# Two transformer layers with attention and mixture-of-experts feed-forward blocks

A Trainium2 kernel in raw Bass, and a series of changes to it. Each change is traced through the code, then its result is given.

The kernel runs two layers over 1024 tokens in four sequences, each with 16 attention heads and a mixture of experts. SP loads weights, ACT takes a high part of each and the vector engine the remainder, and PE forms each product from three matmuls in PSUM. Layer 0 runs 20 ReLU-squared units over all tokens. Layer 1 sorts its token rows by expert into 15 slots of 256 rows in `sorted_d`, which is zeroed first; the GpSimd queue scatters the rows, gathers each slot's weights, and fetches each token's two results from `outputs_d`. The five instruction streams are ordered only by counted waits on named semaphores.

## The inputs

The reference program's inputs, by name, type and shape:

~~~text
L0_attn_x: float32 [4, 256, 256]
L0_attn_w_qkv: float32 [256, 6144]
L0_attn_w_gates: float32 [256, 16]
L0_attn_w_out: float32 [2048, 256]
L0_ffn_router_weight: float32 [16, 256]
L0_ffn_e_bias: float32 [16]
L0_ffn_w_up: float32 [16, 256, 128]
L0_ffn_w_down: float32 [16, 128, 256]
L0_ffn_shared_up: float32 [256, 512]
L0_ffn_shared_down: float32 [512, 256]
L1_attn_Wq: float32 [2048, 256]
L1_attn_Wk: float32 [2048, 256]
L1_attn_Wv: float32 [2048, 256]
L1_attn_Wo: float32 [256, 2048]
L1_ffn_router_w: float32 [8, 256]
L1_ffn_gate_w: float32 [8, 704, 256]
L1_ffn_up_w: float32 [8, 704, 256]
L1_ffn_down_w: float32 [8, 256, 704]
~~~

## The kernel

This version passes the check below. Parts that the changes do not touch are left out, as marked.

~~~python
from contextlib import ExitStack
import concourse.bass as bass
from concourse import mybir
F32 = mybir.dt.float32
F32R = mybir.dt.float32r
U32 = mybir.dt.uint32
ALU = mybir.AluOpType
ACT = mybir.ActivationFunctionType
X_AXIS = mybir.AxisListType.X
P = 128
D = 256
KC = D // P
SEQS = 4
TILES = 8
TOK = TILES * P
HALF = TOK // 2
HEADS = 16
PAIRS = HEADS // 2
E0, SHARED, E1 = 16, 4, 8
UNITS = E0 + SHARED
FULL, TAIL = 5, 64
CH = FULL + 1
ROWS = 2 * P
SLOTS = 2 * TOK // ROWS + E1 - 1
JOBS = CH // 2
JOB_COLS = [2 * KC * 2 * P] * (JOBS - 1) + [KC * 2 * P + KC * P]
JOB_AT = [sum(JOB_COLS[:k]) for k in range(JOBS)]
GU = FULL * KC * 2 * P + KC * P
CAP = 50.0
SCALE = float(P) ** -0.5
CLIP = 1024.0
NEG = -1e30
EPS = 1e-5
def bass_two_layers(nc, x_d, const_d, alibi_d, qk_d, v_d, o_d, router_d, up_d, down_d, gu_d, down1_d,
                    route_d, sorted_d, outputs_d, out_d):
    with ExitStack() as ctx:
        def sb(name, shape, dt=F32):
            return ctx.enter_context(nc.sbuf_tensor(name, shape, dt))
        def sem(name):
            return ctx.enter_context(nc.semaphore(name))
# ... lines 41 to 123 left out
        sig = sb("sig", [P, TILES, 32])
        coef = sb("coef", [P, TILES, UNITS])
        small = sb("small", [P, 8, 32])
        selected = small[:, 0:2, :].rearrange("p a b -> p (a b)")
        weight = small[:, 2, 0:2 * TILES].rearrange("p (c t) -> p c t", c=2)
        groups = sb("groups", [P, TILES, 4])
        choice = sb("choice", [P, TILES, 16])
        rank = sb("rank", [P, TILES, 16])
        per_tile = sb("per_tile", [P, 2, TILES])
# ... lines 133 to 136 left out
        psum = ctx.enter_context(nc.psum_tensor("psum", [P, 8, 512], F32))
        proj_bank, score_bank, prt_bank, z_bank = (0, 1), (2, 3), (4, 5), (6, 7)
        up_bank, down_bank = (0, 1, 2, 3), (4, 5, 6, 7)
        x_loaded, const_loaded = [sem(f"x_loaded{i}") for i in range(2)], sem("const_loaded")
        router_loaded = sem("router_loaded")
        qk_loaded = [sem(f"qk_loaded{s}") for s in range(2)]
        alibi_loaded = [sem(f"alibi_loaded{s}") for s in range(2)]
        v_loaded, o_loaded = sem("v_loaded"), sem("o_loaded")
        up_loaded = [sem(f"up_loaded{s}") for s in range(2)]
        down_loaded = [sem(f"down_loaded{s}") for s in range(2)]
        gu_loaded, down1_loaded = [sem(f"gu_loaded{k}") for k in range(JOBS)], sem("down1_loaded")
        route_loaded, zeros_set, zeros_stored = sem("route_loaded"), sem("zeros_set"), sem("zeros_stored")
        selection_ready, placed, placed_read = sem("selection_ready"), sem("placed"), sem("placed_read")
        rows_ready, sorted_rows = sem("rows_ready"), sem("sorted_rows")
        xs_loaded = [sem(f"xs_loaded{s}") for s in range(2)]
        xs_turned, xs_hi, xs_split = sem("xs_turned"), sem("xs_hi"), sem("xs_split")
        y_copied, y_stored = sem("y_copied"), [sem(f"y_stored{s}") for s in range(2)]
        y_loaded = [[sem(f"y_loaded{choice}_{t}") for t in range(TILES)] for choice in range(2)]
        qk_w_hi, qk_w_split = sem("qk_w_hi"), sem("qk_w_split")
        v_w_hi, v_w_split = sem("v_w_hi"), sem("v_w_split")
        o_w_hi, o_w_split = sem("o_w_hi"), sem("o_w_split")
        up_w_hi, up_w_split = sem("up_w_hi"), sem("up_w_split")
        down_w_hi, down_w_split = sem("down_w_hi"), sem("down_w_split")
        gu_w_hi, gu_w_split = sem("gu_w_hi"), sem("gu_w_split")
        down1_w_hi, down1_w_split = sem("down1_w_hi"), sem("down1_w_split")
        router_hi, router_split = sem("router_hi"), sem("router_split")
        dve_chain = sem("dve_chain")
        var_ready, std_ready = sem("var_ready"), sem("std_ready")
        xn_ready, xn_turned, xn_hi, xn_split = sem("xn_ready"), sem("xn_turned"), sem("xn_hi"), sem("xn_split")
        logits_done, logits_copied, logits_exp = sem("logits_done"), sem("logits_copied"), sem("logits_exp")
        qk_done, qk_copied = sem("qk_done"), sem("qk_copied")
        v_done, v_copied = sem("v_done"), sem("v_copied")
        o_done, o_added = sem("o_done"), sem("o_added")
# ... lines 170 to 174 left out
        z_done, z_hi, z_split = sem("z_done"), sem("z_hi"), sem("z_split")
        up_done, relu_done, square_done, hid_hi, hid_split = (sem("up_done"), sem("relu_done"), sem("square_done"),
                                                              sem("hid_hi"), sem("hid_split"))
        down_done, y_added = sem("down_done"), sem("y_added")
        gu_done, silu_done, mul_done, hid1_hi, hid1_split = (sem("gu_done"), sem("silu_done"), sem("mul_done"),
# ... lines 180 to 182 left out
        stored = sem("stored")
        last_jobs = [(u, 2 * half + i) for half in range(2) for u in (UNITS - 2, UNITS - 1) for i in range(2)]
        block = ctx.enter_context(nc.Block())
        @block.sync
        def _(sp):
# ... lines 188 to 191 left out
            for L in range(2):
                W = 32 if L == 0 else E1
                def load_qk(h, s):
                    sp.dma_start(qk_raw[:, s, :], qk_d[L][h]).then_inc(qk_loaded[s], 16)
                def load_v(p):
                    sp.dma_start(v_raw[:, :], v_d[L][p]).then_inc(v_loaded, 16)
                def load_o(p):
                    sp.dma_start(o_raw[:, :], o_d[L][p]).then_inc(o_loaded, 16)
                def load_alibi(h, s):
                    sp.dma_start(alibi[:, s, :], alibi_d[h]).then_inc(alibi_loaded[s], 16)
# ... lines 202 to 206 left out
                load_v(0)
                load_qk(1, 1)
                if L == 1:
                    sp.wait_ge(o_w_split, PAIRS)
                    load_alibi(0, 0)
                    load_alibi(1, 1)
                load_o(0)
                if L == 0:
                    for u in range(2):
                        sp.dma_start(up_raw[:, u, :], up_d[u]).then_inc(up_loaded[u], 16)
                        sp.dma_start(down_raw[:, u, :], down_d[u]).then_inc(down_loaded[u], 16)
                    sp.dma_start(gu_raw[:, TILES * D:TILES * D + 2 * P + 16], route_d).then_inc(route_loaded, 16)
                    sp.wait_ge(zeros_set, 1)
                    with sp.Fori(0, SLOTS * 2) as i:
                        sp.dma_start(sorted_d[bass.ds(i * P, P), :], zeros).then_inc(zeros_stored, 16)
                    for i in range(2):
                        at_row = (SLOTS - 1) * ROWS + i * P
                        sp.dma_start(outputs_d[at_row:at_row + P, :], zeros).then_inc(zeros_stored, 16)
                def next_pair(p, first=False):
                    sp.wait_ge(qk_w_split, 2 * p + (L * HEADS + 1))
                    load_qk(2 * p + 2, 0)
                    sp.wait_ge(v_w_split, p + (L * PAIRS + 1))
                    load_v(p + 1)
                    sp.wait_ge(qk_w_split, 2 * p + (L * HEADS + 2))
                    load_qk(2 * p + 3, 1)
                    if not first:
                        sp.wait_ge(o_w_split, p + L * PAIRS)
                        load_o(p)
                    if L == 1:
                        sp.wait_ge(max_ready, 16 * p + 8)
                        load_alibi(2 * p + 2, 0)
                        sp.wait_ge(max_ready, 16 * p + 16)
                        load_alibi(2 * p + 3, 1)
# ... lines 240 to 244 left out
                if L == 0:
                    with sp.Fori(0, UNITS // 2 - 1) as i:
                        for s in range(2):
                            sp.wait_ge(up_w_split, 2 * i + (s + 1))
                            sp.dma_start(up_raw[:, s, :], up_d[2 * i + (2 + s)]).then_inc(up_loaded[s], 16)
                            sp.wait_ge(down_w_split, 2 * i + (s + 1))
                            sp.dma_start(down_raw[:, s, :], down_d[2 * i + (2 + s)]).then_inc(down_loaded[s], 16)
                else:
                    def load_rows(s, parity):
                        for i in range(2):
                            sp.dma_start(xs[:, parity, i, :],
                                         sorted_d[bass.ds(s * ROWS + i * P, P), :]).then_inc(xs_loaded[parity], 16)
                    def store_outputs(s, parity):
                        sp.wait_ge(y_copied, s + 1)
# ... lines 259 to 279 left out
        def _(pe):
            def product(out, w, x, first, last):
                nc.tensor.matmul(out, w[1], x[0], start=first, stop=False)
                nc.tensor.matmul(out, w[0], x[1], start=False, stop=False)
                return nc.tensor.matmul(out, w[0], x[0], start=False, stop=last)
            def xn_half(kc, half):
                return tuple(xn_t[:, i, kc, half * HALF:(half + 1) * HALF] for i in range(2))
            def xn_tile(kc, t):
                return tuple(xn_t[:, i, kc, t * P:(t + 1) * P] for i in range(2))
# ... lines 289 to 297 left out
            def router(L, half):
                W = 32 if L == 0 else E1
# ... lines 300 to 438 left out
            def attend_last(L):
                for b in range(SEQS):
                    attend(L * HEADS + HEADS - 1, L * PAIRS + PAIRS - 1, 1, b, False)
            def up(u, s, first):
                pe.wait_ge(up_w_split, u + 1)
                for half in range(2):
                    if not first:
                        pe.wait_ge(relu_done, 2 * u + (half - 3))
                    for kc in range(KC):
                        w = tuple(up_w[:, s, i, kc, :] for i in range(2))
                        last = product(psum[:, up_bank[2 * s + half], :], w, xn_half(kc, half), kc == 0, kc == KC - 1)
                    last.then_inc(up_done, 1)
            def down_two(u, s, j, n, first):
                pe.wait_ge(hid_split, 2 * u + (j // 2 + 1))
                if not first:
                    pe.wait_ge(y_added, n - 3)
                for i in range(2):
                    t = 2 * j + i
                    h = tuple(h0_p[:, s, k, t * P:(t + 1) * P] for k in range(2))
                    last = product(psum[:, down_bank[n % 4 if isinstance(n, int) else j], i * D:(i + 1) * D],
                                   h, (down_w[:, s, 0, :], down_w[:, s, 1, :]), True, True)
                last.then_inc(down_done, 1)
            def down(u, s, first):
                pe.wait_ge(down_w_split, u + 1)
                for j in range(4):
                    down_two(u, s, j, 4 * u + j, first)
# ... lines 465 to 475 left out
            def gate_up(s, parity, k):
                n = JOBS * s + k
                bank = 2 * ((JOBS * parity + k) % 2)
                if k == 0:
                    pe.wait_ge(xs_split, s + 1)
                pe.wait_ge(gu_w_split, n + 1)
                if not (isinstance(s, int) and JOBS * s + k < 2):
                    pe.wait_ge(mul_done, n - 1)
                for c in (2 * k, 2 * k + 1):
                    parts_of = 2 if c < FULL else 1
                    for g in range(parts_of):
                        for kc in range(KC):
                            col = c * KC * 2 * P + kc * parts_of * P + g * P
                            last = product(psum[:, up_bank[bank + c % 2], g * ROWS:(g + 1) * ROWS],
                                           (gu_w[:, 0, col:col + P], gu_w[:, 1, col:col + P]),
                                           (xs_t[:, parity, 0, kc, :], xs_t[:, parity, 1, kc, :]),
                                           kc == 0, kc == KC - 1)
                last.then_inc(gu_done, 1)
# ... lines 494 to 510 left out
            for L in range(2):
# ... lines 512 to 524 left out
                if L == 0:
                    up(0, 0, True)
                    attend_last(L)
                    pe.wait_ge(scores_read, 4 * HEADS)
                    up(1, 1, True)
                    project_out(L, PAIRS - 1, (relu_done, 1))
                    down(0, 0, True)
                    pe.wait_ge(o_added, 4 * PAIRS)
                    up(2, 0, False)
                    down(1, 1, False)
                    with pe.Fori(1, UNITS // 2 - 1) as i:
                        up(2 * i + 1, 1, False)
                        down(2 * i, 0, False)
                        up(2 * i + 2, 0, False)
                        down(2 * i + 1, 1, False)
                    up(UNITS - 1, 1, False)
                    pe.wait_ge(down_w_split, UNITS)
                    for n, (u, j) in enumerate(last_jobs):
                        down_two(u, u % 2, j, 4 * (UNITS - 2) + n, False)
                else:
                    gate_up(0, 0, 0)
                    attend_last(L)
                    gate_up(0, 0, 1)
                    project_out(L, PAIRS - 1, (mul_done, 1))
                    turn_rows(1, 1, 7)
                    pe.wait_ge(o_added, 8 * PAIRS)
                    gate_up(0, 0, 2)
                    pe.wait_ge(pad_zero, 2)
                    slot(1, 1)
                    with pe.Fori(1, (SLOTS - 1) // 2) as i:
                        slot(2 * i, 0)
                        slot(2 * i + 1, 1)
                    for k in range(JOBS):
                        gate_up(SLOTS - 1, 0, k)
                    down1(SLOTS - 2, 1)
                    down1(SLOTS - 1, 0, last_down_w)
        @block.scalar
        def _(act):
            def hi_part(dst, src):
                return nc.scalar.activation(dst, src, ACT.Copy)
            def split_router(L):
                W = 32 if L == 0 else E1
                act.wait_ge(router_loaded, 16 * (L + 1))
                if L == 1:
                    act.wait_ge(logits_done, 1)
                hi_part(router_w[:, 0, :, 0:W], router_raw[:, :, 0:W]).then_inc(router_hi, 1)
            def split_qk(L, p, s, old):
                head = 2 * p + (L * HEADS + s)
                act.wait_ge(qk_loaded[s], 16 * p + 16 * (L * PAIRS + 1))
                if old:
                    act.wait_ge(qk_done, 4 * head - 4)
                hi_part(qk_w[:, s, 0, :, :].rearrange("p a b -> p (a b)"), qk_raw[:, s, :]).then_inc(qk_w_hi, 1)
            def split_v(L, p, old):
                pair = p + L * PAIRS
                act.wait_ge(v_loaded, 16 * pair + 16)
                if old:
                    act.wait_ge(v_done, 4 * pair)
                hi_part(v_w[:, 0, :, :].rearrange("p a b -> p (a b)"), v_raw[:, :]).then_inc(v_w_hi, 1)
            def split_o(L, p, old):
                pair = p + L * PAIRS
                act.wait_ge(o_loaded, 16 * pair + 16)
                if old:
                    act.wait_ge(o_done, 4 * pair)
                hi_part(o_w[:, 0, :, :].rearrange("p a b -> p (a b)"), o_raw[:, :]).then_inc(o_w_hi, 1)
            def split_up(u, s, old):
                act.wait_ge(up_loaded[s], 8 * u + (16 - 8 * s))
                if old:
                    act.wait_ge(up_done, 2 * u - 2)
                hi_part(up_w[:, s, 0, :, :].rearrange("p a b -> p (a b)"), up_raw[:, s, :]).then_inc(up_w_hi, 1)
            def split_down(u, s, old):
                act.wait_ge(down_loaded[s], 8 * u + (16 - 8 * s))
                if old:
                    act.wait_ge(down_done, 4 * u - 4)
                hi_part(down_w[:, s, 0, :], down_raw[:, s, :]).then_inc(down_w_hi, 1)
            def split_gu(s, k):
                act.wait_ge(gu_loaded[k], 16 * s + 16)
                if not (isinstance(s, int) and s == 0):
                    act.wait_ge(gu_done, JOBS * s + (k - JOBS + 1))
                cols = slice(JOB_AT[k], JOB_AT[k] + JOB_COLS[k])
                hi_part(gu_w[:, 0, cols], gu_raw[:, cols]).then_inc(gu_w_hi, 1)
            def split_down1(s, weights=down1_w):
                act.wait_ge(down1_loaded, 16 * s + 16)
                if isinstance(s, int) and s == SLOTS - 1:
                    act.wait_ge(gu_done, JOBS * s + 2)
                elif not (isinstance(s, int) and s == 0):
                    act.wait_ge(down1_done, s)
                hi_part(weights[:, 0, :, :].rearrange("p a b -> p (a b)"), down1_raw[:, :]).then_inc(down1_w_hi, 1)
            def take_rows(s, parity, bank):
                act.wait_ge(xs_turned, s + 1)
                hi_part(xs_t[:, parity, 0, :, :].rearrange("p c r -> p (c r)"), psum[:, bank, :]).then_inc(xs_hi, 1)
            def copy_turned(head, b):
                act.wait_ge(turned, 4 * head + (b + 1))
                nc.scalar.activation(pr_t[:, b, :], psum[:, prt_bank[b % 2], 0:3 * P],
                                     ACT.Copy).then_inc(turned_copied, 1)
            def softcap(head):
                for b in range(SEQS):
                    act.wait_ge(scores_done, 4 * head + (b + 1))
                    nc.scalar.activation(sc[:, b, :], psum[:, score_bank[b % 2], 0:3 * P], ACT.Tanh,
                                         scale=SCALE / CAP).then_inc(scores_read, 1)
# ... lines 624 to 636 left out
            def take_z(head, pair, s, old):
                for j in range(2):
                    act.wait_ge(z_done, 2 * head + (j + 1))
                    if old and s == 0 and j == 0:
                        act.wait_ge(o_done, 4 * pair)
                    hi_part(z_p[:, s, 0, j * HALF:(j + 1) * HALF], psum[:, z_bank[j], :]).then_inc(z_hi, 1)
            def copy_v(pair, j):
                act.wait_ge(v_done, 4 * pair + (j + 1))
                nc.scalar.activation(v_sb[:, 2 * j:2 * j + 2, :].rearrange("p a b -> p (a b)"),
                                     psum[:, proj_bank[j % 2], :], ACT.Copy).then_inc(v_copied, 1)
# ... lines 647 to 660 left out
                def weights1():
                    if not last:
                        split_qk(L, p + 1, 1, True)
                        split_v(L, p + 1, True)
# ... lines 665 to 692 left out
                    split_up(0, 0, False)
                    split_up(1, 1, False)
                if L == 1 and last:
                    for k in range(1, JOBS):
                        split_gu(0, k)
                take_z(2 * pair, pair, 0, not first)
                if last:
                    split_o(L, p, True)
                if L == 1 and last:
                    take_rows(0, 0, score_bank[0])
                if not last:
                    copy_qk(2 * pair + 2, 0, turning=2 * pair + 1)
                else:
                    for b in range(SEQS):
                        copy_turned(2 * pair + 1, b)
            def hidden(u, s):
                for half in range(2):
                    act.wait_ge(up_done, 2 * u + (half + 1))
                    nc.scalar.activation(hid[:, half, :], psum[:, up_bank[2 * s + half], :],
                                         ACT.Relu).then_inc(relu_done, 1)
                for half in range(2):
                    act.wait_ge(relu_done, 2 * u + (half + 1))
                    nc.scalar.activation(hid[:, half, :], hid[:, half, :], ACT.Square).then_inc(square_done, 1)
                for half in range(2):
                    act.wait_ge(square_done, 2 * u + (half + 1))
                    hi_part(h0_p[:, s, 0, half * HALF:(half + 1) * HALF], hid[:, half, :]).then_inc(hid_hi, 1)
            def unit(u, s, up_old, down_old, more=True):
                if more:
                    split_up(u + 1, 1 - s, up_old)
                act.wait_ge(hid_split, 2 * u)
                hidden(u, s)
                split_down(u, s, down_old)
            def silu(s, parity, k):
                n, at = JOBS * s + k, (JOBS * parity + k) % 2
                act.wait_ge(gu_done, n + 1)
                if not (isinstance(s, int) and JOBS * s + k < 2):
                    act.wait_ge(mul_done, n - 1)
                nc.scalar.activation(gate1[:, at, :, :], psum[:, 2 * at:2 * at + 2, 0:ROWS],
                                     ACT.Silu).then_inc(silu_done, 1)
            def take_hidden(s, parity, k):
                act.wait_ge(mul_done, JOBS * s + (k + 1))
                at = (JOBS * parity + k) % 2
                if k < JOBS - 1:
                    last = hi_part(h1_p[:, parity, 0, 2 * k:2 * k + 2, :], hid1[:, at, :, :])
                else:
                    hi_part(h1_p[:, parity, 0, 2 * k, :], hid1[:, at, 0, :])
                    last = hi_part(h1_p[0:TAIL, parity, 0, FULL, :], hid1[0:TAIL, at, 1, :])
                last.then_inc(hid1_hi, 1)
            def copy_outputs(s, parity):
# ... lines 742 to 770 left out
            for L in range(2):
# ... lines 772 to 797 left out
                if L == 0:
# ... lines 799 to 801 left out
                    unit(1, 1, True, False)
                    with act.Fori(1, UNITS // 2 - 1) as i:
                        unit(2 * i, 0, True, True)
                        unit(2 * i + 1, 1, True, True)
                    unit(UNITS - 2, 0, True, True)
                    unit(UNITS - 1, 1, True, True, more=False)
                else:
                    silu(0, 0, 0)
# ... lines 810 to 819 left out
                    slot(1, 1)
                    with act.Fori(1, (SLOTS - 1) // 2) as i:
                        slot(2 * i, 0)
                        slot(2 * i + 1, 1)
                    last_slot(SLOTS - 1)
        @block.gpsimd
        def _(pool):
            def mask(head, b):
                pool.wait_ge(scores_read, 4 * head + (b + 1))
                blocks = sc[:, b, :].rearrange("p (c k) -> p c k", c=3)[:, 0:3:2, :]
                nc.gpsimd.tensor_tensor(blocks, blocks, future.unsqueeze(1).to_broadcast([P, 2, P]),
                                        ALU.add).then_inc(masked, 1)
            nc.gpsimd.memset(zeros, 0.0).then_inc(zeros_set, 1)
            pool.wait_ge(const_loaded, 16)
            with pool.Fori(0, HEADS) as head:
                for b in range(SEQS):
                    mask(head, b)
            pool.wait_ge(rows_ready, 1)
            pool.wait_ge(zeros_stored, 16 * 2 * (SLOTS + 1))
            pool.wait_ge(xn_ready, 2 * TILES)
            for t in range(TILES):
                for choice_no in range(2):
                    nc.gpsimd.indirect_dma_start(sorted_d, bass.IndirectOffsetOnAxis(token_row[:, choice_no, t:t + 1], 0),
                                                 xn[1][:, t, :], None).then_inc(sorted_rows, 16)
                    pool.wait_ge(sorted_rows, 32 * t + (16 * choice_no + 16))
            def gather_gu(s):
                for k in range(JOBS):
                    if s > 0:
                        pool.wait_ge(gu_w_split, JOBS * (s - 1) + k + 1)
                    nc.gpsimd.indirect_dma_start(gu_raw[:, JOB_AT[k]:JOB_AT[k] + JOB_COLS[k]], None, gu_d[k],
                                                 bass.IndirectOffsetOnAxis(weight_row[:, s:s + 1], 0)
                                                 ).then_inc(gu_loaded[k], 16)
            def gather_down(s):
                if s > 0:
                    pool.wait_ge(down1_w_split, s)
                nc.gpsimd.indirect_dma_start(down1_raw[:, :], None, down1_d,
                                             bass.IndirectOffsetOnAxis(weight_row[:, s:s + 1], 0)
                                             ).then_inc(down1_loaded, 16)
            gather_gu(0)
            gather_down(0)
            pool.wait_ge(qk_done, 8 * HEADS)
            for parity in range(2):
                nc.gpsimd.memset(h1_p[TAIL:P, parity, :, FULL, :].bitcast(F32), 0.0).then_inc(pad_zero, 1)
            gather_gu(1)
            for s in range(2, SLOTS):
                gather_gu(s)
                gather_down(s - 1)
            gather_down(SLOTS - 1)
            for choice_no in (1, 0):
                for parity in range(2):
                    before = SLOTS - choice_no
                    pool.wait_ge(y_stored[parity], 32 * ((before + 1 - parity) // 2))
                for t in range(TILES):
                    nc.gpsimd.indirect_dma_start(y_back[:, t, choice_no, :], None, outputs_d,
                                                 bass.IndirectOffsetOnAxis(token_row[:, choice_no, t:t + 1], 0)
                                                 ).then_inc(y_loaded[choice_no][t], 16)
        @block.vector
        def _(dve):
            links = [0]
            def link(ins):
                links[0] += 1
                ins.then_inc(dve_chain, 1)
                dve.wait_ge(dve_chain, links[0])
            def lo_part(dst, src, hi):
                return nc.vector.tensor_tensor(dst, src, hi.bitcast(F32), ALU.subtract)
            def split_router(L):
                W = 32 if L == 0 else E1
                dve.wait_ge(router_hi, L + 1)
                lo_part(router_w[:, 1, :, 0:W], router_raw[:, :, 0:W], router_w[:, 0, :, 0:W]).then_inc(router_split, 1)
            def split_qk(L, p, s):
                head = 2 * p + (L * HEADS + s)
                dve.wait_ge(qk_w_hi, head + 1)
                lo_part(qk_w[:, s, 1, :, :].rearrange("p a b -> p (a b)"), qk_raw[:, s, :],
                        qk_w[:, s, 0, :, :].rearrange("p a b -> p (a b)")).then_inc(qk_w_split, 1)
            def split_v(L, p):
                dve.wait_ge(v_w_hi, p + (L * PAIRS + 1))
                lo_part(v_w[:, 1, :, :].rearrange("p a b -> p (a b)"), v_raw[:, :],
                        v_w[:, 0, :, :].rearrange("p a b -> p (a b)")).then_inc(v_w_split, 1)
            def split_o(L, p):
                dve.wait_ge(o_w_hi, p + (L * PAIRS + 1))
                lo_part(o_w[:, 1, :, :].rearrange("p a b -> p (a b)"), o_raw[:, :],
                        o_w[:, 0, :, :].rearrange("p a b -> p (a b)")).then_inc(o_w_split, 1)
            def split_up(u, s):
                dve.wait_ge(up_w_hi, u + 1)
                lo_part(up_w[:, s, 1, :, :].rearrange("p a b -> p (a b)"), up_raw[:, s, :],
                        up_w[:, s, 0, :, :].rearrange("p a b -> p (a b)")).then_inc(up_w_split, 1)
            def split_down(u, s):
                dve.wait_ge(down_w_hi, u + 1)
                lo_part(down_w[:, s, 1, :], down_raw[:, s, :], down_w[:, s, 0, :]).then_inc(down_w_split, 1)
            def split_gu(s, k):
                dve.wait_ge(gu_w_hi, JOBS * s + (k + 1))
                cols = slice(JOB_AT[k], JOB_AT[k] + JOB_COLS[k])
                lo_part(gu_w[:, 1, cols], gu_raw[:, cols], gu_w[:, 0, cols]).then_inc(gu_w_split, 1)
            def split_down1(s, weights=down1_w):
                dve.wait_ge(down1_w_hi, s + 1)
                lo_part(weights[:, 1, :, :].rearrange("p a b -> p (a b)"), down1_raw[:, :],
                        weights[:, 0, :, :].rearrange("p a b -> p (a b)")).then_inc(down1_w_split, 1)
            def take_rows(s, parity, bank):
                dve.wait_ge(xs_hi, s + 1)
                lo_part(xs_t[:, parity, 1, :, :].rearrange("p c r -> p (c r)"), psum[:, bank, :],
                        xs_t[:, parity, 0, :, :].rearrange("p c r -> p (c r)")).then_inc(xs_split, 1)
            def variances(L, half):
# ... lines 922 to 924 left out
                for t in tiles:
                    if L == 1 and t % 2 == 0:
                        dve.wait_ge(y_added, 4 * (UNITS - 2) + last_jobs.index((UNITS - 1, t // 2)) + 1)
                    last = nc.vector.bn_stats(stats[:, t, :], x_sb[:, t, :])
                link(last)
# ... lines 930 to 964 left out
            def router_scores(L):
                W = 32 if L == 0 else E1
# ... lines 967 to 969 left out
                if L == 0:
                    nc.vector.memset(coef[:, :, E0:UNITS], 1.0).then_inc(logits_copied, 1)
                    dve.wait_ge(logits_exp, 1)
                    link(nc.vector.tensor_scalar(sig[:, :, :], sig[:, :, :], 1.0, None, ALU.add))
# ... lines 974 to 984 left out
            def choose0_groups():
# ... lines 986 to 1002 left out
                link(nc.vector.tensor_scalar(groups[:, :, :], rank[:, :, 0:4], 2.0, None, ALU.is_lt))
                by_group = choice[:, :, :].rearrange("p t (g e) -> p t g e", e=4)
                link(nc.vector.tensor_tensor(by_group, by_group,
                                             groups[:, :, :].unsqueeze(3).to_broadcast([P, TILES, 4, 4]), ALU.mult))
            def choose0_rank(t):
                rank_of(choice[:, t:t + 4, :], E0, 4, beats, ties, tri16, rank[:, t:t + 4, :])
            def choose0_weights():
                prob = sig[:, :, 0:E0]
                link(nc.vector.tensor_scalar(rank[:, :, :], rank[:, :, :], 2.0, None, ALU.is_lt))
                link(nc.vector.tensor_tensor(rank[:, :, :], rank[:, :, :], prob, ALU.mult))
                link(nc.vector.tensor_reduce(per_tile[:, 0, :], rank[:, :, :], X_AXIS, ALU.add))
                link(nc.vector.tensor_scalar(per_tile[:, 0, :], per_tile[:, 0, :], 1e-20, None, ALU.add))
                link(nc.vector.reciprocal(per_tile[:, 1, :], per_tile[:, 0, :]))
                link(nc.vector.tensor_tensor(coef[:, :, 0:E0], rank[:, :, :],
                                             per_tile[:, 1, :].unsqueeze(2).to_broadcast([P, TILES, E0]), ALU.mult))
            def choose1():
                rank_of(sig[:, :, 0:E1], E1, TILES, beats1, ties1, tri8, rank[:, :, 0:E1])
                chosen = selected.rearrange("p (t e) -> p t e", e=E1)
                nc.vector.tensor_scalar(chosen, rank[:, :, 0:E1], 2.0, None, ALU.is_lt).then_inc(selection_ready, 1)
                dve.wait_ge(selection_ready, 1)
                link(nc.vector.tensor_tensor(coef[:, :, 0:E1], chosen, sig[:, :, 0:E1], ALU.mult))
            def read_places():
                dve.wait_ge(placed, 1)
                n = TILES * E1
                dve.wait_ge(zeros_stored, 16 * 2 * (SLOTS + 1))
                nc.vector.tensor_copy(position, psum[:, score_bank[1], 0:n])
                nc.vector.tensor_copy(count, psum[:, score_bank[1], n:n + E1]).then_inc(placed_read, 1)
                dve.wait_ge(placed_read, 1)
            def choose_rows():
                link(nc.vector.tensor_scalar(used, count, 0.5, None, ALU.is_gt))
                for k in range(1, TOK // ROWS):
                    link(nc.vector.scalar_tensor_tensor(out=used, in0=count, scalar=float(k * ROWS) + 0.5, in1=used,
                                                        op0=ALU.is_gt, op1=ALU.add))
                square = by_expert.rearrange("p (i j) -> p i j", i=E1)
                link(nc.vector.tensor_tensor(square, tri8, used.unsqueeze(1).to_broadcast([P, E1, E1]), ALU.mult))
                link(nc.vector.tensor_reduce(start, square, X_AXIS, ALU.add))
                nc.vector.tensor_tensor(end_slot, start, used, ALU.add)
                by_tile = row_of.rearrange("p (t e) -> p t e", e=E1)
                link(nc.vector.scalar_tensor_tensor(out=by_tile, in0=start.unsqueeze(1).to_broadcast([P, TILES, E1]),
                                                    scalar=float(ROWS), in1=position.rearrange("p (t e) -> p t e", e=E1),
                                                    op0=ALU.mult, op1=ALU.add))
                link(nc.vector.scalar_tensor_tensor(out=mark, in0=row_of, scalar=1.0, in1=selected,
# ... lines 1045 to 1050 left out
                nc.vector.tensor_scalar(token_row[:, 1, :], both_marks, -1.0, 0.0, ALU.add, ALU.max)
                for choice_no, compare in enumerate((ALU.is_equal, ALU.is_lt)):
                    link(nc.vector.tensor_tensor(by_tile, marks, first_mark.unsqueeze(2).to_broadcast([P, TILES, E1]),
                                                 compare))
                    link(nc.vector.tensor_tensor(by_tile, by_tile, coef[:, :, 0:E1], ALU.mult))
                    link(nc.vector.tensor_reduce(weight[:, choice_no, :], by_tile, X_AXIS, ALU.add))
                ends = past.rearrange("p (s e) -> p s e", e=E1 - 1)
                link(nc.vector.tensor_tensor(ends, slot_number.unsqueeze(2).to_broadcast([P, SLOTS, E1 - 1]),
                                             end_slot[:, 0:E1 - 1].unsqueeze(1).to_broadcast([P, SLOTS, E1 - 1]),
                                             ALU.is_ge))
                link(nc.vector.tensor_reduce(expert_of, ends, X_AXIS, ALU.add))
                nc.vector.scalar_tensor_tensor(out=weight_row[:, 0:SLOTS], in0=expert_of, scalar=float(P),
                                               in1=own_row.to_broadcast([P, SLOTS]), op0=ALU.mult,
                                               op1=ALU.add).then_inc(rows_ready, 1)
            def clip_scores(head):
                for b in range(SEQS):
                    dve.wait_ge(scores_done, 4 * head + (b + 1))
                    nc.vector.tensor_scalar(sc[:, b, :], psum[:, score_bank[b % 2], 0:3 * P], -CLIP / SCALE,
                                            CLIP / SCALE, ALU.max, ALU.min).then_inc(scores_read, 1)
# ... lines 1070 to 1091 left out
                def gate_at(b):
                    return sig[:, 2 * b:2 * b + 2, bass.ds(2 * p + (E0 + s), 1)].rearrange("p a b -> p (a b)")
                def add(j):
                    if adding is not None:
                        add_out(adding, j)
# ... lines 1097 to 1116 left out
            def add_out(pair, j):
                dve.wait_ge(o_done, 4 * pair + (j + 1))
                x2 = x_sb[:, 2 * j:2 * j + 2, :].rearrange("p a b -> p (a b)")
                nc.vector.tensor_tensor(x2, psum[:, proj_bank[j % 2], :], x2, ALU.add).then_inc(o_added, 1)
# ... lines 1121 to 1173 left out
            def hidden_lo(u, s):
                for half in range(2):
                    dve.wait_ge(hid_hi, 2 * u + (half + 1))
                    cols = slice(half * HALF, (half + 1) * HALF)
                    lo_part(h0_p[:, s, 1, cols], hid[:, half, :], h0_p[:, s, 0, cols]).then_inc(hid_split, 1)
            def add_two(u, j, n):
                dve.wait_ge(down_done, n + 1)
# ... lines 1181 to 1192 left out
            def add_unit(u):
                for j in range(4):
                    add_two(u, j, 4 * u + j)
# ... lines 1196 to 1201 left out
            def multiply(s, parity, k):
                n, at = JOBS * s + k, (JOBS * parity + k) % 2
                dve.wait_ge(silu_done, n + 1)
                if not (isinstance(s, int) and JOBS * s + k < 2):
                    dve.wait_ge(hid1_split, n - 1)
                if k < JOBS - 1:
                    last = nc.vector.tensor_tensor(hid1[:, at, :, :], gate1[:, at, :, :],
                                                   psum[:, 2 * at:2 * at + 2, ROWS:2 * ROWS], ALU.mult)
                else:
                    nc.vector.tensor_tensor(hid1[:, at, 0, :], gate1[:, at, 0, :], psum[:, 2 * at, ROWS:2 * ROWS],
                                            ALU.mult)
                    last = nc.vector.tensor_tensor(hid1[0:TAIL, at, 1, :], gate1[0:TAIL, at, 1, :],
                                                   psum[TAIL:2 * TAIL, 2 * at + 1, 0:ROWS], ALU.mult)
                last.then_inc(mul_done, 1)
            def take_hidden(s, parity, k):
                dve.wait_ge(hid1_hi, JOBS * s + (k + 1))
                at = (JOBS * parity + k) % 2
                if k < JOBS - 1:
                    last = lo_part(h1_p[:, parity, 1, 2 * k:2 * k + 2, :], hid1[:, at, :, :],
                                   h1_p[:, parity, 0, 2 * k:2 * k + 2, :])
                else:
                    lo_part(h1_p[:, parity, 1, 2 * k, :], hid1[:, at, 0, :], h1_p[:, parity, 0, 2 * k, :])
                    last = lo_part(h1_p[0:TAIL, parity, 1, FULL, :], hid1[0:TAIL, at, 1, :],
                                   h1_p[0:TAIL, parity, 0, FULL, :])
                last.then_inc(hid1_split, 1)
# ... lines 1227 to 1233 left out
                split_gu(s + 1, 1)
                take_hidden(s, parity, 1)
                split_down1(s)
                multiply(s, parity, 2)
                split_gu(s + 1, 2)
            def last_slot(s):
                multiply(s, 0, 0)
                take_hidden(s - 1, 1, 2)
                multiply(s, 0, 1)
                take_hidden(s, 0, 0)
                split_down1(s, last_down_w)
                take_hidden(s, 0, 1)
                multiply(s, 0, 2)
                take_hidden(s, 0, 2)
            def add_choice(choice_no, t):
                dve.wait_ge(y_loaded[choice_no][t], 16)
                if choice_no == 0:
                    dve.wait_ge(final, t + 1)
                nc.vector.scalar_tensor_tensor(out=x_sb[:, t, :], in0=y_back[:, t, choice_no, :],
                                               scalar=weight[:, choice_no, t:t + 1], in1=x_sb[:, t, :],
                                               op0=ALU.mult, op1=ALU.add).then_inc(final, 1)
            for L in range(2):
                variances(L, 0)
                normalise_x(L, 0)
                if L == 1:
                    for n in range(4, 8):
                        add_two(*last_jobs[n], 4 * (UNITS - 2) + n)
                variances(L, 1)
                split_qk(L, 0, 0)
                split_xn(L, 0)
                normalise_x(L, 1)
# ... lines 1265 to 1276 left out
                def add_last_out():
                    for j in range(4):
                        add_out(L * PAIRS + PAIRS - 1, j)
# ... lines 1280 to 1315 left out
def kernel(L0_attn_x, L0_attn_w_qkv, L0_attn_w_gates, L0_attn_w_out, L0_ffn_router_weight, L0_ffn_e_bias,
# ... lines 1317 to 1321 left out
    def a(v):
        return np.asarray(v)
    def chunks(w):
        return w.reshape(KC, P, -1).transpose(1, 0, 2)
# ... lines 1326 to 1331 left out
    HD = HEADS * P
# ... lines 1333 to 1341 left out
    def inner(w):
        w = w.transpose(0, 2, 1).reshape(E1, KC, P, -1).transpose(0, 2, 1, 3)
        return w[..., 0:wide].reshape(E1, P, KC, FULL, P).transpose(0, 1, 3, 2, 4), w[..., wide:]
# ... lines 1345 to 1351 left out
    def before(n):
        return np.broadcast_to(np.tril(np.ones((n, n), np.float32), -1).reshape(1, n * n), (P, n * n))
# ... lines 1354 to 1368 left out
    def give(name, array):
        arrays[name] = np.ascontiguousarray(array)
        return nc.dram_tensor(name, arrays[name].shape, F32, kind="ExternalInput").ap()
# ... lines 1372 to 1380 left out
    sorted_d = nc.dram_tensor("sorted_rows", (SLOTS * ROWS, D), F32, kind="Internal").ap()
    outputs_d = nc.dram_tensor("expert_outputs", (SLOTS * ROWS, D), F32, kind="Internal").ap()
    out_d = nc.dram_tensor("out", (P, TILES, D), F32, kind="ExternalOutput").ap()
# ... lines 1384 to 1388 left out
~~~

## The check

Each version is built for the chip and then run in the instruction-level simulator with its race detector on. The run must end, and the outputs must be finite and agree with the reference within bounds. A version can fail by a data race (a PSUM bank conflict among them), a semaphore race, a deadlock, NaN or inf, wrong values, a read of memory that it has not written, or a refusal by the build. The simulator fills memory that was never written with NaN and refuses most reads of bytes that still belong to an earlier tile.

## Change 1, to the kernel above

~~~diff
--- before.py
+++ after.py
@@ -151,7 +151,7 @@
         xs_loaded = [sem(f"xs_loaded{s}") for s in range(2)]
         xs_turned, xs_hi, xs_split = sem("xs_turned"), sem("xs_hi"), sem("xs_split")
         y_copied, y_stored = sem("y_copied"), [sem(f"y_stored{s}") for s in range(2)]
-        y_loaded = [[sem(f"y_loaded{choice}_{t}") for t in range(TILES)] for choice in range(2)]
+        y_loaded = [sem(f"y_loaded{t}") for t in range(TILES)]
         qk_w_hi, qk_w_split = sem("qk_w_hi"), sem("qk_w_split")
         v_w_hi, v_w_split = sem("v_w_hi"), sem("v_w_split")
         o_w_hi, o_w_split = sem("o_w_hi"), sem("o_w_split")
@@ -219,9 +219,6 @@
                     sp.wait_ge(zeros_set, 1)
                     with sp.Fori(0, SLOTS * 2) as i:
                         sp.dma_start(sorted_d[bass.ds(i * P, P), :], zeros).then_inc(zeros_stored, 16)
-                    for i in range(2):
-                        at_row = (SLOTS - 1) * ROWS + i * P
-                        sp.dma_start(outputs_d[at_row:at_row + P, :], zeros).then_inc(zeros_stored, 16)
                 def next_pair(p, first=False):
                     sp.wait_ge(qk_w_split, 2 * p + (L * HEADS + 1))
                     load_qk(2 * p + 2, 0)
@@ -835,7 +832,7 @@
                 for b in range(SEQS):
                     mask(head, b)
             pool.wait_ge(rows_ready, 1)
-            pool.wait_ge(zeros_stored, 16 * 2 * (SLOTS + 1))
+            pool.wait_ge(zeros_stored, 16 * 2 * SLOTS)
             pool.wait_ge(xn_ready, 2 * TILES)
             for t in range(TILES):
                 for choice_no in range(2):
@@ -872,7 +869,7 @@
                 for t in range(TILES):
                     nc.gpsimd.indirect_dma_start(y_back[:, t, choice_no, :], None, outputs_d,
                                                  bass.IndirectOffsetOnAxis(token_row[:, choice_no, t:t + 1], 0)
-                                                 ).then_inc(y_loaded[choice_no][t], 16)
+                                                 ).then_inc(y_loaded[t], 16)
         @block.vector
         def _(dve):
             links = [0]
@@ -1024,7 +1021,7 @@
             def read_places():
                 dve.wait_ge(placed, 1)
                 n = TILES * E1
-                dve.wait_ge(zeros_stored, 16 * 2 * (SLOTS + 1))
+                dve.wait_ge(zeros_stored, 16 * 2 * SLOTS)
                 nc.vector.tensor_copy(position, psum[:, score_bank[1], 0:n])
                 nc.vector.tensor_copy(count, psum[:, score_bank[1], n:n + E1]).then_inc(placed_read, 1)
                 dve.wait_ge(placed_read, 1)
@@ -1246,7 +1243,7 @@
                 multiply(s, 0, 2)
                 take_hidden(s, 0, 2)
             def add_choice(choice_no, t):
-                dve.wait_ge(y_loaded[choice_no][t], 16)
+                dve.wait_ge(y_loaded[t], 32 - 16 * choice_no)
                 if choice_no == 0:
                     dve.wait_ge(final, t + 1)
                 nc.vector.scalar_tensor_tensor(out=x_sb[:, t, :], in0=y_back[:, t, choice_no, :],
~~~

The change drops the two stores of `zeros` into the last slot of `outputs_d`, lowers both `zeros_stored` waits to match, and gives each tile one `y_loaded` semaphore for both choices. Two things are to be checked: whether the choice 1 gathers read only rows of `outputs_d` already written, and whether `y_loaded[t]` at 16 can only mean that the choice 1 gather has landed.

Before the choice 1 gathers `before` is 14, so the GpSimd queue waits for `32 * 7` on each `y_stored`: slots 0 to 13. `choose_rows` starts each expert at `start` times `ROWS`, a slot boundary, so a token's two experts lie in different slots. Choice 1 is the mark that compares `ALU.is_lt` with `first_mark`, the lower row, so its slot is at most 13 and is written. Thirty zero stores of 16 still meet both waits for 480.

Both gathers of a tile now add 16 to `y_loaded[t]`. Between the two rounds that queue waits only for `y_stored[0]` to go from 224 to 256; it waits neither for `y_loaded` nor for `final`, which `add_choice` raises. The Trainium skill's DMA page says that 16 engines each post a separate +1 and that DMAs in flight on one semaphore mix. Eight engines can have posted for both gathers and eight for neither. `add_choice(1, t)` then passes at 16 with choice 1 rows missing from `y_back`: a semaphore race.

Verdict: it fails with a semaphore race.

Result: the version failed with a semaphore race.

~~~text
SemaphoreRace: Pool (I-5088) increments semaphore 134:y_loaded0 from 16 to 32 and is not ordered after DVE (I-6844)'s wait for it >= 16, which can be met by Pool (I-5062) (incremented it to 16) and also by this update: on hardware the wait may pass after either.
~~~

## Change 2, to the kernel above

~~~diff
--- before.py
+++ after.py
@@ -151,7 +151,7 @@
         xs_loaded = [sem(f"xs_loaded{s}") for s in range(2)]
         xs_turned, xs_hi, xs_split = sem("xs_turned"), sem("xs_hi"), sem("xs_split")
         y_copied, y_stored = sem("y_copied"), [sem(f"y_stored{s}") for s in range(2)]
-        y_loaded = [[sem(f"y_loaded{choice}_{t}") for t in range(TILES)] for choice in range(2)]
+        y_loaded = [sem(f"y_loaded{t}") for t in range(TILES)]
         qk_w_hi, qk_w_split = sem("qk_w_hi"), sem("qk_w_split")
         v_w_hi, v_w_split = sem("v_w_hi"), sem("v_w_split")
         o_w_hi, o_w_split = sem("o_w_hi"), sem("o_w_split")
@@ -835,7 +835,7 @@
                 for b in range(SEQS):
                     mask(head, b)
             pool.wait_ge(rows_ready, 1)
-            pool.wait_ge(zeros_stored, 16 * 2 * (SLOTS + 1))
+            pool.wait_ge(zeros_stored, 16 * 2 * SLOTS)
             pool.wait_ge(xn_ready, 2 * TILES)
             for t in range(TILES):
                 for choice_no in range(2):
@@ -872,7 +872,7 @@
                 for t in range(TILES):
                     nc.gpsimd.indirect_dma_start(y_back[:, t, choice_no, :], None, outputs_d,
                                                  bass.IndirectOffsetOnAxis(token_row[:, choice_no, t:t + 1], 0)
-                                                 ).then_inc(y_loaded[choice_no][t], 16)
+                                                 ).then_inc(y_loaded[t], 16)
         @block.vector
         def _(dve):
             links = [0]
@@ -1024,7 +1024,7 @@
             def read_places():
                 dve.wait_ge(placed, 1)
                 n = TILES * E1
-                dve.wait_ge(zeros_stored, 16 * 2 * (SLOTS + 1))
+                dve.wait_ge(zeros_stored, 16 * 2 * SLOTS)
                 nc.vector.tensor_copy(position, psum[:, score_bank[1], 0:n])
                 nc.vector.tensor_copy(count, psum[:, score_bank[1], n:n + E1]).then_inc(placed_read, 1)
                 dve.wait_ge(placed_read, 1)
@@ -1246,7 +1246,7 @@
                 multiply(s, 0, 2)
                 take_hidden(s, 0, 2)
             def add_choice(choice_no, t):
-                dve.wait_ge(y_loaded[choice_no][t], 16)
+                dve.wait_ge(y_loaded[t], 32 - 16 * choice_no)
                 if choice_no == 0:
                     dve.wait_ge(final, t + 1)
                 nc.vector.scalar_tensor_tensor(out=x_sb[:, t, :], in0=y_back[:, t, choice_no, :],
~~~

The change lowers both `zeros_stored` waits to `16 * 2 * SLOTS`, keeps all stores that raise that semaphore, and merges the two `y_loaded` semaphores of each tile. Two things are to be checked: whether that count on `zeros_stored` proves every store finished that the waits guard, and whether `y_loaded[t]` at 16 proves that the choice 1 rows are in `y_back`.

SP issues 30 stores into `sorted_d` and two into `outputs_d`, 512 in all, so 480 by count alone leaves 32 open. Behind them SP loads `up_d` through unit 19 over 128 partitions. By the Trainium skill's DMA page such a load uses all 16 engines, and an engine's increment lands after its earlier writes. ACT's `split_up` for unit 19 waits for `up_loaded[1]` at 160, PE's `up(UNITS - 1, 1, False)` needs that split, and `variances(1, 0)` needs unit 19's first sums. Layer 1's `read_places` and `rows_ready` come later, so all 32 stores are finished at both waits.

`y_loaded[t]` receives 16 from each of the tile's two gathers, and `add_choice(1, t)` waits for 16. Before choice 0 the GpSimd queue waits only on `y_stored`, which counts stored slots, not landed gathers or finished additions. With both gathers in flight, eight engines can have posted twice and eight not at all. The wait passes with choice 1 rows missing, a semaphore race.

Verdict: it fails with a semaphore race.

Result: the version failed with a semaphore race.

~~~text
SemaphoreRace: Pool (I-5090) increments semaphore 134:y_loaded0 from 16 to 32 and is not ordered after DVE (I-6846)'s wait for it >= 16, which can be met by Pool (I-5064) (incremented it to 16) and also by this update: on hardware the wait may pass after either.
~~~

## Change 3, to the kernel above

~~~diff
--- before.py
+++ after.py
@@ -835,7 +835,7 @@
                 for b in range(SEQS):
                     mask(head, b)
             pool.wait_ge(rows_ready, 1)
-            pool.wait_ge(zeros_stored, 16 * 2 * (SLOTS + 1))
+            pool.wait_ge(zeros_stored, 16 * 2 * SLOTS)
             pool.wait_ge(xn_ready, 2 * TILES)
             for t in range(TILES):
                 for choice_no in range(2):
~~~

The change lowers the count of `zeros_stored` for which the GpSimd queue waits before scattering rows into `sorted_d`, and leaves the wait in `read_places` alone. Two things are to be checked: whether every zero store into `sorted_d` has landed before the first scatter, and whether `rows_ready` is raised only after the full count waited for in `read_places`.

SP raises `zeros_stored` by 16 for each of 32 stores: 30 into `sorted_d` in the `Fori` and two into `outputs_d`, 512 in all. The GpSimd queue now waits for 480, a sum that 28 stores into `sorted_d` and the two into `outputs_d` would also give. That wait alone does not cover the last `sorted_d` stores. In front of it on the same queue stands `pool.wait_ge(rows_ready, 1)`, so the first scatter also follows everything that `rows_ready` follows.

`rows_ready` is raised by the last instruction of `choose_rows`, which writes `weight_row` from `expert_of`. That comes from `end_slot`, from `used`, and so from `count`. `read_places` writes `count` behind `dve.wait_ge(zeros_stored, 16 * 2 * (SLOTS + 1))`, still 512, and the vector queue is strictly in order. Since 512 is the whole sum, every store has landed before `count` exists, hence before `rows_ready` and before any scatter. The wait for 480 is already met when it is reached.

Verdict: it passes the check.

Result: the version passed the check.

## Change 4, to the kernel above

~~~diff
--- before.py
+++ after.py
@@ -1024,7 +1024,7 @@
             def read_places():
                 dve.wait_ge(placed, 1)
                 n = TILES * E1
-                dve.wait_ge(zeros_stored, 16 * 2 * (SLOTS + 1))
+                dve.wait_ge(zeros_stored, 16 * 2 * SLOTS)
                 nc.vector.tensor_copy(position, psum[:, score_bank[1], 0:n])
                 nc.vector.tensor_copy(count, psum[:, score_bank[1], n:n + E1]).then_inc(placed_read, 1)
                 dve.wait_ge(placed_read, 1)
~~~

The change lowers the count of `zeros_stored` for which `read_places` waits on the vector engine, and leaves the GpSimd wait and all the stores alone. Two things are to be checked: whether every store that reads `zeros` has finished before the vector engine writes any bytes shared with it, and whether every zero store into `sorted_d` has landed before the first scatter.

SP reads `zeros` in 32 stores, 30 into `sorted_d` and two into `outputs_d`, 512 in all; 480 by count alone leaves 32 open. Behind them on the same queue come layer 0's `up_d` loads through unit 19, each over 128 partitions. The Trainium skill's DMA page gives such a transfer all 16 engines, and an engine's semaphore write lands after all its earlier writes.

ACT's `split_up` for unit 19 waits for `up_loaded[1]` at 160, all ten loads on it. PE's `up(UNITS - 1, 1, False)` waits for that split, and the vector queue passes `variances(1, 0)` only with unit 19's first products added. `read_places` serves layer 1's experts, behind that. So every store has finished with `zeros` before any vector write that follows this wait.

The GpSimd queue still waits for `16 * 2 * (SLOTS + 1)`, 512. Thirty-two stores of 16 reach exactly that, and only with every increment in. The scatters stand behind it, so `sorted_d` is wholly zeroed first.

Verdict: it passes the check.

Result: the version passed the check.
